# A change to a kernel

A Trainium2 kernel in Tile. Each change is traced through the code before it is run; then its result is given, and at the end why.

## The inputs

From the reference program:

~~~python
kernel_name = 'mk_prb_d2_jaxref_r8_7fa0b8'
~~~

The reference program's inputs, by name, type and shape:

~~~text
L0_attn_x: float32 [8, 512, 128]
L0_attn_Wk: float32 [128, 128]
L0_attn_Wq: float32 [128, 128]
L0_attn_Wv: float32 [128, 128]
L0_attn_Wo: float32 [128, 128]
L0_attn_bo: float32 [128]
L0_attn_kln_w: float32 [8]
L0_attn_kln_b: float32 [8]
L0_attn_qln_w: float32 [8]
L0_attn_qln_b: float32 [8]
L0_ffn_norm_gamma: float32 [128]
L0_ffn_slot_norm_gamma: float32 [128]
L0_ffn_slot_embeds: float32 [8, 64, 128]
L0_ffn_w1: float32 [8, 128, 512]
L0_ffn_b1: float32 [8, 512]
L0_ffn_w2: float32 [8, 512, 128]
L0_ffn_b2: float32 [8, 128]
L1_attn_w_q12: float32 [128, 256]
L1_attn_w_k12: float32 [128, 256]
L1_attn_w_v: float32 [128, 128]
L1_attn_lambda_q1: float32 [128]
L1_attn_lambda_k1: float32 [128]
L1_attn_lambda_q2: float32 [128]
L1_attn_lambda_k2: float32 [128]
L1_ffn_ln1_weight: float32 [128]
L1_ffn_ln1_bias: float32 [128]
L1_ffn_ln2_weight: float32 [128]
L1_ffn_ln2_bias: float32 [128]
L1_ffn_qkv_weight: float32 [256, 128]
L1_ffn_proj_weight: float32 [128, 128]
L1_ffn_router_weight: float32 [128, 8]
L1_ffn_moe_w1: float32 [8, 128, 512]
L1_ffn_moe_w2: float32 [8, 512, 128]
~~~

## The kernel

This version passes the check below. Parts that the changes do not touch are left out, as marked.

~~~python
import math
from contextlib import ExitStack
import concourse.bass as bass
import concourse.tile as tile
from concourse import mybir
from concourse.masks import make_identity
from concourse._compat import with_exitstack
F32 = mybir.dt.float32
I32 = mybir.dt.int32
U32 = mybir.dt.uint32
AF = mybir.ActivationFunctionType
ALU = mybir.AluOpType
AX = mybir.AxisListType
PSUM = bass.MemoryType.PSUM
DRAM = bass.MemoryType.DRAM
P = 128
EPS = 1e-5
NEG = -1.0e30
BIG = 3.0e38
@with_exitstack
def kernel_body(ctx: ExitStack, tc: tile.TileContext, a: dict, out: bass.AP):
    nc = tc.nc
    NB, T, D = a["L0_attn_x"].shape
    NI = T // P
    NT = NB * NI
    H, S = 16, 8
    G = H // 4
    NE, HID = 8, 512
    NHC = HID // P
    NS = 64
    NM = NE * NS // P
    HB = 4
    CAP = 1280
    NCT = CAP // P
    LAMBDA_INIT = 0.8
    W = D + 4
    FAR = 20000.0
    const = ctx.enter_context(tc.tile_pool(name="const", bufs=1))
    xpool = ctx.enter_context(tc.tile_pool(name="xpool", bufs=1))
    dram = ctx.enter_context(tc.tile_pool(name="dram", bufs=1, space=DRAM))
    small = ctx.enter_context(tc.tile_pool(name="small", bufs=3))
    ps = {}
    def psum_s(name):
        return ps["s"].tile([P, 2, 512], F32, tag="s", name=name)
    def psum_o(name, pool="o"):
        return ps[pool].tile([P, 512], F32, tag="o", name=name)
    def psum_t(name, pool="t"):
        return ps[pool].tile([P, 512], F32, tag="t", name=name)
    x_all = xpool.tile([P, NB, NI, D], F32, name="x_all")
    xn = xpool.tile([P, NB, NI, D], F32, name="xn")
# ... lines 51 to 55 left out
    wka = ffa.enter_context(tc.tile_pool(name="wkfa", bufs=2, side="right"))
    wkb = ffb.enter_context(tc.tile_pool(name="wkfb", bufs=2, side="right"))
    se = wkb.tile([P, NM, D], F32, name="se", bufs=1)
# ... lines 59 to 61 left out
    gcol = const.tile([P, 2], F32, name="gcol")
    for n, key in enumerate(("L0_ffn_norm_gamma", "L0_ffn_slot_norm_gamma")):
        nc.scalar.dma_start(out=gcol[:, n : n + 1], in_=a[key].unsqueeze(1))
    wqkv0 = const.tile([P, 3 * D], F32, name="wqkv0")
# ... lines 66 to 68 left out
    lnrow = const.tile([4, H, S], F32, name="lnrow")
# ... lines 70 to 73 left out
    wo0 = const.tile([P, D], F32, name="wo0")
    nc.sync.dma_start(out=wo0, in_=a["L0_attn_Wo"])
    w1_0 = wkb.tile([P, NE, HID], F32, name="w1_0", bufs=1)
    nc.sync.dma_start(out=w1_0, in_=a["L0_ffn_w1"].rearrange("e d h -> d e h"))
    w2_0 = wkb.tile([P, NE, NHC, D], F32, name="w2_0", bufs=1)
    nc.sync.dma_start(out=w2_0, in_=a["L0_ffn_w2"].rearrange("e (c p) d -> p e c d", p=P))
    b1c = wkb.tile([P, NE, NHC], F32, name="b1c", bufs=1)
    nc.sync.dma_start(out=b1c, in_=a["L0_ffn_b1"].rearrange("e (c p) -> p e c", p=P))
    b2c = wkb.tile([P, NM, D], F32, name="b2c", bufs=1)
# ... lines 83 to 87 left out
    def row_broadcast(ap, n, name):
        t = const.tile([P, n], F32, name=name)
        nc.sync.dma_start(out=t, in_=ap.unsqueeze(0).to_broadcast([P, n]))
        return t
    bo_bc = row_broadcast(a["L0_attn_bo"], D, "bo_bc")
    powers = const.tile([P, 2, NI], F32, name="powers")
    for n, v in enumerate((-0.5, -1.0)):
        nc.gpsimd.memset(powers[:, n], v)
    ident = const.tile([P, P], F32, name="ident")
    make_identity(nc, ident)
    cmask = const.tile([P, 512], F32, name="cmask")
# ... lines 99 to 103 left out
    def rsqrt(out_, in_, eps=EPS):
        if eps:
            nc.gpsimd.tensor_scalar(out=out_, in0=in_, scalar1=eps, scalar2=None, op0=ALU.add)
            in_ = out_
        nc.gpsimd.tensor_tensor(out=out_, in0=in_, in1=powers[:, 0, 0 : in_.shape[1]], op=ALU.pow)
    def newton_guess(y, v):
        nc.vector.tensor_scalar(
            out=y.bitcast(I32), in0=v.bitcast(I32), scalar1=-0.5, scalar2=1597463007.0,
            op0=ALU.mult, op1=ALU.add,
        )
    def transpose4(name, blocks, pool="t"):
        t = psum_t(name, pool)
        for k, blk in enumerate(blocks):
            nc.tensor.transpose(t[:, k * P : (k + 1) * P], blk, ident)
        return t
    xs = dram.tile([NE * CAP, W], F32, name="xs")
    l1p = {}
    def l1_load():
# ... lines 122 to 124 left out
        ):
            l1p[name] = const.tile([P, n], F32, name=name)
            nc.sync.dma_start(out=l1p[name], in_=a[key])
        cols = const.tile([P, 4], F32, name="cols")
# ... lines 129 to 131 left out
        lam = wkb.tile([P, 4, D], F32, name="lam", bufs=1)
# ... lines 133 to 137 left out
        wnat = wkb.tile([P, 3, D], F32, name="wnat", bufs=1)
# ... lines 139 to 146 left out
    def l1_fold():
        cols, lam, wnat = l1p["cols"], l1p["lam"], l1p["wnat"]
        lprod = wkb.tile([P, 2, D], F32, name="lprod", bufs=1)
        nc.gpsimd.tensor_tensor(out=lprod, in0=lam[:, 0:4:2], in1=lam[:, 1:4:2], op=ALU.mult)
        lsum = const.tile([P, 2], F32, name="lsum")
        nc.vector.tensor_reduce(out=lsum, in_=lprod, axis=AX.X, op=ALU.add)
        nc.scalar.activation(lsum, lsum, AF.Exp)
        nlam = const.tile([P, 1], F32, name="nlam")
# ... lines 155 to 158 left out
        qkvT = wkb.tile([P, 8, 32], F32, name="qkvT", bufs=1)
        nc.scalar.copy(qkvT.rearrange("p v c -> p (v c)"), t[:, : 2 * D])
        projT = const.tile([P, D], F32, name="projT")
# ... lines 162 to 166 left out
        sh = wkb.tile([P, 2, P], F32, name="sh", bufs=1)
# ... lines 168 to 172 left out
        bias = const.tile([P, 2 * D + NE], F32, name="bias")
        nc.scalar.copy(bias, pb[:, : 2 * D + NE])
        qkvw = const.tile([P, 2 * D], F32, name="qkvw")
        nc.vector.tensor_scalar(out=qkvw, in0=qkv2, scalar1=cols[:, 0:1], scalar2=None, op0=ALU.mult)
        wrw = const.tile([P, NE], F32, name="wrw")
        nc.vector.tensor_scalar(out=wrw, in0=l1p["wr"], scalar1=cols[:, 2:3], scalar2=None, op0=ALU.mult)
        l1p["projT"], l1p["bias"], l1p["qkvw"], l1p["wrw"] = projT, bias, qkvw, wrw
    def weave(*runs):
        runs = [list(r) for r in runs]
        while runs:
            for r in list(runs):
                if r[0] > 0:
                    r[0] -= 1
                elif next(r[1], "end") == "end":
                    runs.remove(r)
    fp = ExitStack()
    for k, n in (("s", 4), ("o", 2), ("t", 2)):
        ps[k] = fp.enter_context(tc.tile_pool(name=f"ps_{k}", bufs=n, space=PSUM))
    def in_order(start, end=None):
        free = mybir.DependencyInfo(mybir.DependencyClass.NoSync, mybir.DependencyReason.DATA)
        last = {}
        for ins in list(nc.cur_bb.bb.instructions)[start:end]:
            if ins.engine in engines:
                if ins.engine in last:
                    tc.add_manual_dep(ins, last[ins.engine], free, reason="order of the trace")
                last[ins.engine] = ins.name
    engines = (nc.tensor.engine, nc.vector.engine, nc.scalar.engine, nc.gpsimd.engine)
    mv_all = xpool.tile([P, NB, NI, 2], F32, name="mv_all")
    rs_all = xpool.tile([P, NB, 2, NI], F32, name="rs_all")
    def ln_rows(b):
        stt = small.tile([P, 4, 6], F32, tag="bn_st", name=f"st_x0_{b}")
        for i in range(NI):
            nc.vector.bn_stats(out=stt[:, i, :], in_=x_all[:, b, i])
            nc.vector.bn_aggr(out=mv_all[:, b, i, :], in_=stt[:, i, :])
    def ln_roots(b):
        rs, var = rs_all[:, b], mv_all[:, b, :, 1]
        nc.vector.tensor_scalar(out=rs[:, 0], in0=var, scalar1=EPS, scalar2=None, op0=ALU.add)
        nc.vector.scalar_tensor_tensor(
            out=rs[:, 1], in0=rs[:, 0], scalar=1e-24 / D, in1=var, op0=ALU.mult, op1=ALU.max
        )
        nc.gpsimd.tensor_tensor(
            out=rs, in0=rs, in1=powers[:, 0].unsqueeze(1).to_broadcast([P, 2, NI]), op=ALU.pow
        )
    def ln_apply0(b, n, out_):
        for i in range(NI):
            nc.vector.tensor_scalar(
                out=out_[:, i], in0=x_all[:, b, i], scalar1=mv_all[:, b, i, 0:1], scalar2=rs_all[:, b, n, i : i + 1],
                op0=ALU.subtract, op1=ALU.mult,
            )
    snT = wka.tile([P, NE * NS], F32, name="snT", bufs=1)
    sn = wkb.tile([P, NM, D], F32, name="sn", bufs=1)
    def slots_norm():
        ss = small.tile([P, 4], F32, tag="ss", name="ss_sn")
        for c in range(NM):
            nc.scalar.activation(sn[:, c], se[:, c], AF.Square, accum_out=ss[:, c : c + 1])
        nc.vector.tensor_scalar(out=ss, in0=ss, scalar1=1e-24, scalar2=1.0 / D, op0=ALU.max, op1=ALU.mult)
        ri = small.tile([P, 4], F32, tag="ri", name="ri_sn")
        rsqrt(ri, ss, 0.0)
        return ri
    def slots_in(ri):
        for c in range(NM):
            nc.vector.tensor_scalar(
                out=sn[:, c], in0=se[:, c], scalar1=ri[:, c : c + 1], scalar2=None, op0=ALU.mult
            )
        nc.vector.tensor_tensor(out=gcol[:, 1:2], in0=gcol[:, 0:1], in1=gcol[:, 1:2], op=ALU.mult)
        t = transpose4("snT_p", [sn[:, c] for c in range(NM)])
        nc.scalar.activation(snT, t, AF.Identity, scale=gcol[:, 1:2])
    ff = {}
    def soft(u, k, lhs, rhs, half):
        if k == 0:
            ff["sm", u] = small.tile([P, 4], F32, tag="sm", name=f"sm_{u}")
        for k in (k, k + 1):
            lg = psum_t(f"lg_{u}_{k}", half)
            nc.tensor.matmul(lg, lhsT=lhs(k), rhs=rhs, start=True, stop=True)
            nm = small.tile([P, 1], F32, tag="nm", name=f"nm_{u}_{k}")
            nc.vector.tensor_reduce(out=nm, in_=lg, axis=AX.X, op=ALU.max, negate=True)
            ff["ex", u, k] = ex = wka.tile([P, T], F32, tag="ex", name=f"ex_{u}_{k}", bufs=7)
            nc.scalar.activation(ex, lg, AF.Exp, bias=nm, accum_out=ff["sm", u][:, k : k + 1])
    def xn2_in(b):
        ff["xn2", b] = xn2 = wkb.tile([P, NI, D], F32, tag="xn2", name=f"xn2_{b}", bufs=3)
        ln_apply0(b, 1, xn2)
    def dispatch(b):
        u = f"d{b}"
        def start():
            t = transpose4(f"xn2T_p{b}", [ff["xn2", b][:, i] for i in range(NI)])
            ff["xn2T", b] = xn2T = wka.tile([P, T], F32, tag="xn2T", name=f"xn2T_{b}", bufs=NB)
            nc.scalar.copy(xn2T, t)
        def logits(k):
            soft(u, k, lambda c: snT[:, c * P : (c + 1) * P], ff["xn2T", b], "s")
        def scale(k):
            rd = small.tile([P, 2], F32, tag="rd", name=f"rd_{b}_{k}")
            nc.vector.reciprocal(rd, ff["sm", u][:, k : k + 2])
            for c in (k, k + 1):
                ex = ff["ex", u, c]
                nc.vector.tensor_scalar(
                    out=ex, in0=ex, scalar1=rd[:, c - k : c - k + 1], scalar2=None, op0=ALU.mult
                )
        def turn(k):
            if k == 0:
                ff["disp"] = wkb.tile([P, NI, NE * NS], F32, tag="disp", name=f"disp_{b}", bufs=1)
            for c in (k, k + 1):
                t = transpose4(f"dt_{b}_{c}", [ff["ex", u, c][:, i * P : (i + 1) * P] for i in range(NI)])
                nc.scalar.copy(ff["disp"][:, :, c * P : (c + 1) * P], t.rearrange("p (i m) -> p i m", i=NI))
        def end():
            r0 = b // HB
            if b % HB == 0:
                ff["slT", r0] = wkb.tile([P, NE, HB, NS], F32, tag="slT", name=f"slT_{r0}")
# ... lines 280 to 289 left out
    def combine(b, pool="s"):
        u = f"c{b}"
        def logits(k):
            xn2T = ff["xn2T", b]
            soft(u, k, lambda i: xn2T[:, i * P : (i + 1) * P], snT, pool)
        def turn(k):
            if k == 0:
                ff["comb", b] = wka.tile([P, NM, T], F32, tag="comb", name=f"comb_{b}")
                ff["rc", b] = rc = small.tile([P, NI], F32, tag="rc", name=f"rc_{b}")
                nc.vector.reciprocal(rc, ff["sm", u])
            for i in (k, k + 1):
                t = transpose4(f"ct_{b}_{i}", [ff["ex", u, i][:, c * P : (c + 1) * P] for c in range(NM)])
                (nc.vector.tensor_copy if i % 2 else nc.scalar.copy)(
                    ff["comb", b][:, :, i * P : (i + 1) * P], t.rearrange("p (c n) -> p c n", c=NM)
                )
        def end():
            pf = psum_o(f"pf_{b}") if pool == "s" else psum_t(f"pf_{b}")
            for i in range(NI):
# ... lines 308 to 319 left out
        last = None
        ds = [b for kind, b in todo if kind is dispatch]
        made = {}
        def rows_of(b):
            if b is not None and ("xn2", b) not in ff:
                xn2_in(b)
        def begin(b):
            if b is not None and b not in made:
                rows_of(b)
                made[b] = dispatch(b)
                made[b][0]()
        def after_(b):
            n = ds.index(b) + 1 if b in ds else len(ds)
            return ds[n] if n < len(ds) else None
# ... lines 334 to 361 left out
    def slot_ffn(r0):
        slT = ff["slT", r0]
        ff["eo", r0] = eo = wka.tile([P, NM, HB, D], F32, tag="eo", name=f"eo_{r0}")
        def up(e):
            hT = wkb.tile([P, NHC, HB * NS], F32, tag="hT", name=f"hT_{r0}_{e}", bufs=4)
# ... lines 367 to 404 left out
    def chain(*gens):
        for g in gens:
            yield from g
    def pause(n):
        for _ in range(n):
            yield
    def rest_in():
        for b in range(3, NB):
            ln_rows(b)
            yield
            ln_roots(b)
            yield
    def late_in(bs):
        for b in bs:
            ln_apply0(b, 0, xn[:, b])
            yield
            nc.gpsimd.tensor_tensor(
                out=x_all[:, b], in0=x_all[:, b], in1=bo_bc.unsqueeze(1).to_broadcast([P, NI, D]), op=ALU.add
            )
            yield
    first = len(nc.cur_bb.bb.instructions)
    warm = psum_o("warm")
    for _ in range(5):
# ... lines 428 to 430 left out
    ri = slots_norm()
# ... lines 432 to 443 left out
    def attention_in():
        wm = const.tile([P, 2 * H], F32, name="wm")
# ... lines 446 to 451 left out
        rows = const.tile([P, H], F32, name="rows")
# ... lines 453 to 460 left out
        jrow = const.tile([P, 4], F32, name="jrow")
        nc.vector.tensor_reduce(out=jrow, in_=rows.rearrange("p (r j) -> p j r", r=4), axis=AX.X, op=ALU.add)
        jone = const.tile([P, 4], F32, name="jone")
# ... lines 464 to 466 left out
        lnc = const.tile([P, 4], F32, name="lnc")
# ... lines 468 to 473 left out
        kw = const.tile([P, 4], F32, name="kw")
        nc.vector.tensor_scalar(out=kw, in0=jrow, scalar1=lnc[:, 2:3], scalar2=None, op0=ALU.mult)
        kb = const.tile([P, 4], F32, name="kb")
# ... lines 477 to 481 left out
    for _ in jobs([(combine, 0), (dispatch, 6), (combine, 1), (dispatch, 7)]):
# ... lines 483 to 486 left out
    sput = const.tile([P, 2, NT], U32, name="sput")
    place = const.tile([P, NT], F32, name="place")
    tri = const.tile([P, P], F32, name="tri")
    ones = const.tile([P, P], F32, name="ones")
    rev = const.tile([P, NI, NE], F32, name="rev")
    seen = const.tile([P, NE], F32, name="seen")
# ... lines 493 to 509 left out
    class Between:
        def __getattr__(self, op):
            def run(*args, **kw):
                n = max(math.prod(v.shape[1:]) for v in (*args, *kw.values()) if isinstance(v, bass.AP))
                room[0] -= 0.1 + 0.001 * n
                return getattr(nc.vector, op)(*args, **kw)
            return run
    dve = Between()
    spare = [0.0]
    class Beside:
        def __getattr__(self, op):
            def run(out_, in_, *args, **kw):
                spare[0] -= 0.17 + 0.0008 * math.prod(out_.shape[1:])
                return getattr(nc.scalar, op)(out_, in_, *args, **kw)
            return run
    act = Beside()
    def ln_stats(name, rows):
        stt = small.tile([P, 4, 6], F32, tag="bn_st", name=f"st_{name}")
        mv = small.tile([P, 4, 2], F32, tag="bn_mv", name=f"mv_{name}")
# ... lines 529 to 533 left out
        rs = small.tile([P, 4], F32, tag="bn_rs", name=f"rs_{name}")
        rsqrt(rs, mv[:, :, 1])
        nmr = small.tile([P, 4], F32, tag="nmr", name=f"nmr_{name}")
# ... lines 537 to 540 left out
    def ln_apply(outs, rows, rs, nmr):
        for k, (o, r) in enumerate(zip(outs, rows)):
            act.activation(o, r, AF.Identity, bias=nmr[:, k : k + 1], scale=rs[:, k : k + 1])
            yield 1, "act"
    passed = set()
    PRODS, BEHIND = 4, 1
    def after(what, s_):
        while s_ >= 0 and (what, s_) not in passed:
            yield 1, ""
    def lead(s_):
        wk, qkv = lw["wk"], lw["qkv"]
        n = s_ + 1
        def wt(tag, shape, **kw):
            return wk.tile([P] + shape, F32, tag=f"l_{tag}", name=f"l_{tag}_{s_}", **kw)
# ... lines 555 to 558 left out
        r2 = small.tile([P, 4], F32, tag="r2", name=f"r2_{s_}")
# ... lines 560 to 566 left out
        for ip in range(NI // 2):
            pq = psum_t(f"pqkv_{s_}_{ip}")
            for k in range(2):
                i = 2 * ip + k
                nc.tensor.matmul(
                    pq[:, k * 256 : (k + 1) * 256], lhsT=xnT[:, s_, i * P : (i + 1) * P], rhs=l1p["qkvw"],
                    start=True, stop=True,
                )
            for k in range(2):
# ... lines 576 to 583 left out
        yield from after("sc", s_ - 1)
        sc = wt("sc", [NI * H, NB])
        q = qkv[:, s_, :, :, 0:2].rearrange("p i v r s -> p (i v) r s")
        def of(t, c):
            return qkv[:, t, :, :, c].rearrange("p i v s -> p (i v) s").unsqueeze(2).to_broadcast([P, NI * H2, 2, S])
        def prod(kind, t):
            return wt("prod", [NI * H2, 2, S], bufs=PRODS)
        def sum_q(t, pr):
            dve.tensor_reduce(
                out=sc[:, :, t], in_=pr.rearrange("p x r s -> p (x r) s"), axis=AX.X, op=ALU.add
            )
        behind = []
        for t in range(n):
            pr = prod("q", t)
            nc.gpsimd.tensor_tensor(out=pr, in0=of(t, 2), in1=q, op=ALU.mult)
            behind.append((t, pr))
            if len(behind) > BEHIND:
# ... lines 601 to 623 left out
        behind = []
# ... lines 625 to 675 left out
        def rtile(name, shape=(NI, NE)):
            return small.tile([P] + list(shape), F32, tag=f"r_{name}", name=f"r_{name}_{s_}", bufs=1)
        def over_e(t):
            return t.unsqueeze(2).to_broadcast([P, NI, NE])
# ... lines 680 to 742 left out
        at_ = rtile("at", (2, NI))
# ... lines 744 to 754 left out
        late = rtile("late", (2, NI))
# ... lines 756 to 763 left out
        for i in range(NI):
            m = s_ * NI + i
            for k in range(2):
# ... lines 767 to 772 left out
                tc.add_manual_dep(put.ins, l1p["fill"].ins.name, sync, reason="zeros come first")
# ... lines 774 to 777 left out
    with ExitStack() as at:
        pads = at.enter_context(tc.tile_pool(name="pads", bufs=1, reuse_waits="tile"))
        wkp = at.enter_context(tc.tile_pool(name="wkp", bufs=1, reuse_waits="tile"))
        PW = S + 1
        def v_of(t):
            return t[:, :, PW:].rearrange("p i (h z w) -> p i h z w", z=2, w=PW)[:, :, :, 0]
        vpads, mcols = [], []
        for n in range(3):
            t = pads.tile([P, NI, PW * (2 * H + 1)], F32, name=f"vpad{n}")
# ... lines 787 to 789 left out
        for n in range(4):
            t = pads.tile([P, NI, P], F32, name=f"mcol{n}")
# ... lines 792 to 794 left out
        NG = NI * 2 * H
        ORDER = (0, 2, 1, 3)
        st = {}
        def newton_step(name, eng, y, v):
            z = small.tile(list(y.shape), F32, tag="nw_z", name=f"nwz_{name}", bufs=2)
            eng.tensor_tensor(out=z, in0=y, in1=y, op=ALU.mult)
            eng.tensor_tensor(out=z, in0=z, in1=v, op=ALU.mult)
            eng.tensor_scalar(out=z, in0=z, scalar1=-0.5, scalar2=1.5, op0=ALU.mult, op1=ALU.add)
            eng.tensor_tensor(out=y, in0=y, in1=z, op=ALU.mult)
        def prep_xT(b):
            t = transpose4(f"xnT_{b}", [xn[:, b, i] for i in range(NI)])
            st["xnT", b] = wkp.tile([P, T], F32, tag="xnT", name=f"xnT_{b}")
            act.copy(st["xnT", b], t)
            st["qk", b] = wkp.tile([P, NI, 2 * H, S], F32, tag="qk", name=f"qk_{b}")
        def prep_qkv(b, i):
# ... lines 810 to 815 left out
            if i == 0:
                st["sq", b] = wkp.tile([P, NG, S], F32, tag="sq", name=f"sq_{b}")
# ... lines 818 to 824 left out
        def prep_var(b):
            s2 = small.tile([P, NG], F32, tag="s2", name=f"s2_{b}", bufs=2)
            dve.tensor_reduce(out=s2, in_=st["sq", b], axis=AX.X, op=ALU.add)
            nc.vector.tensor_scalar(out=s2, in0=s2, scalar1=1.0 / S, scalar2=EPS, op0=ALU.mult, op1=ALU.add)
            y = small.tile([P, NG], F32, tag="nw_y", name=f"nwy_{b}", bufs=2)
            newton_guess(y, s2)
            st["s2", b], st["rs", b] = s2, y
        def prep_rs(b, k):
            newton_step(f"{b}_{k}", nc.gpsimd if b else nc.vector, st["rs", b], st["s2", b])
        def prep_norm(b, n):
            rs = st["rs", b].rearrange("p (i h) -> p i h", i=NI)[:, :, n * H : (n + 1) * H]
            qk = st["qk", b][:, :, n * H : (n + 1) * H, :]
            (nc.gpsimd if b else nc.vector).tensor_tensor(
                out=qk, in0=qk, in1=rs.unsqueeze(3).to_broadcast([P, NI, H, S]), op=ALU.mult
            )
        def prep_T(b, n):
            qk = st["qk", b]
            t = transpose4(
                f"{'qk'[n]}T_p{b}", [qk[:, i, n * H : (n + 1) * H].rearrange("p h s -> p (h s)") for i in range(NI)]
            )
            if n == 0:
                st["qT", b] = wkp.tile([P, T], F32, tag="qT", name=f"qT_{b}", bufs=2)
                act.activation(st["qT", b], t, AF.Identity, bias=lnc[:, 1:2], scale=lnc[:, 0:1])
            else:
                st["kTp", b] = t
        def prep_k(b, j):
            k = wkp.tile([P, T], F32, tag="kj", name=f"kj_{b}_{j}", bufs=9)
            act.activation(k, st["kTp", b], AF.Identity, bias=kb[:, j : j + 1], scale=kw[:, j : j + 1])
            st["k", b, j] = k
        PREP = {
# ... lines 855 to 871 left out
        MSUB = ((3,), (2,), (1, 0))
        ESUB = ((0,), (1,), (2, 3))
        def m_head(g, k, r):
# ... lines 875 to 887 left out
            for i in MSUB[k]:
                w = (i + 1) * P
                junk = wk.tile([P, T], F32, tag="junk", name=f"junk_{g}_{i}_{r}", bufs=1)
# ... lines 891 to 896 left out
        def q2_make(b, half):
            t = transpose4(f"mT_{b}_{half}", [mcols[2 * (b % 2) + half][:, i] for i in range(NI)])
            q2 = wk.tile([P, T], F32, tag="q2", name=f"q2_{b}_{half}", bufs=3)
            dve.tensor_tensor(out=q2, in0=t, in1=st["qT", b], op=ALU.add)
            st["q2", b, half] = q2
        def e_head(g, k, r):
            b, j = g // G, ORDER[g % G]
            rr = slice(32 * r, 32 * r + 32)
            if r == 0:
                st["pt", g, k] = wke.tile([P, 4, T], F32, tag="pt", name=f"pt_{g}_{k}", bufs=3)
# ... lines 907 to 916 left out
        def e_mask(g, k):
            pt = st["pt", g, k].rearrange("p r (z w) -> p r z w", z=2)
            n = len(ESUB[k])
            nc.gpsimd.affine_select(
                out=pt[:, :, :n, :P], in_=pt[:, :, :n, :P], pattern=[[0, 4], [0, n], [1, P]],
                compare_op=ALU.is_ge, fill=0.0, base=0, channel_multiplier=-1,
            )
# ... lines 924 to 938 left out
        def out_copy(h):
            osb = wke.tile([P, T], F32, tag="osb", name=f"osb_{h}", bufs=1)
            act.copy(osb, st["po", h])
            st["osb", h] = osb
        def out_att(h):
            b, j = h // 2, ORDER[2 * (h % 2)]
            if h % 2 == 0:
                st["att", b] = wke.tile([P, NI, D], F32, tag="att", name=f"att_{b}")
            osb = st["osb", h]
            t = transpose4(f"ot_{h}", [osb[:, i * P : (i + 1) * P] for i in range(NI)])
            t4 = t.rearrange("p (x q) -> p x q", q=32)[:, :, : 2 * PW].rearrange("p x (z w) -> p x z w", z=2)
            rec = small.tile([P, 4 * NI, 2], F32, tag="rec", name=f"rec_{h}")
            dve.reciprocal(rec, t4[:, :, :, S])
            dve.tensor_tensor(
                out=st["att", b].rearrange("p i (r z j s) -> p (i r) z j s", r=4, z=2, j=2)[:, :, :, j],
                in0=t4[:, :, :, 0:S], in1=rec.unsqueeze(3).to_broadcast([P, 4 * NI, 2, S]), op=ALU.mult,
            )
        def out_T(b):
            t = transpose4(f"attT_{b}", [st["att", b][:, i] for i in range(NI)])
            st["attT", b] = wke.tile([P, T], F32, tag="attT", name=f"attT_{b}", bufs=1)
            act.copy(st["attT", b], t)
        def out_x(b):
            pw = psum_t(f"pw_{b}")
            for i in range(NI):
                nc.tensor.matmul(
                    pw[:, i * D : (i + 1) * D], lhsT=st["attT", b][:, i * P : (i + 1) * P], rhs=wo0,
                    start=True, stop=True,
                )
            dve.tensor_tensor(
                out=x_all[:, b], in0=pw.rearrange("p (i d) -> p i d", i=NI), in1=x_all[:, b], op=ALU.add
            )
        AHEAD = 8
        N3 = 3 * NB * G
        fp.close()
        ps["t"] = at.enter_context(tc.tile_pool(name="ps_t0", bufs=7, space=PSUM))
        ps["o"] = at.enter_context(tc.tile_pool(name="ps_o0", bufs=1, space=PSUM))
        wk = at.enter_context(tc.tile_pool(name="wk0", bufs=2, reuse_waits="tile"))
        po_all = psum_o("po")
        nc.vector.memset(po_all, 0.0)
        def last_combine(b):
            return combine(b, "t")
        rest = jobs([(last_combine, b) for b in range(4, NB)])
        pieces = [lambda piece=piece: piece(0) for piece in PREP.values()]
        for what in "pcppppcpcpppcpcpccppppp":
            if what == "c":
                next(rest)
            else:
                pieces.pop(0)()
        routing_in()
        ascale = D ** (-0.25)
        OUT = (1.0 - LAMBDA_INIT) * math.sqrt(D)
        dd = {}
        EARLY = (0,)
        def home(b, tag, shape, name, i=0, **kw):
            if b not in EARLY:
                return lw["wka"].tile(shape, F32, tag=tag, name=name, **kw)
            if tag == "ex1":
                t = wkp.tile([P, NG, S], F32, tag="sq", name=name) if i % 2 == 0 else wkp.tile([P, NI, 2 * H, S], F32, tag="qk", name=name).rearrange("p i h s -> p (i h) s")
                return t.rearrange("p (k a) s -> p k (a s)", k=2)
            if tag == "dT":
                return mcols[1 + i % 3].rearrange("p i c -> p (i c)")
            if tag == "po":
                return mcols[0].rearrange("p i c -> p (i c)")
            if tag == "sqj1":
                return wk.tile([P, T], F32, tag="junk", name=name, bufs=1)[:, :D]
            t = wkp.tile([P, T], F32, tag="kj", name=name, bufs=9)
            return t.rearrange("p (i d) -> p i d", i=NI) if len(shape) == 3 else t
        def diff_qk(b):
            for n, (w, c) in enumerate((("wq1", 0), ("wk1", 0), ("wq1", 1), ("wk1", 1))):
                pq = psum_t(f"pqk_{b}_{n}")
                nc.tensor.matmul(pq, lhsT=l1p[w][:, c * D : (c + 1) * D], rhs=xnT[:, b], start=True, stop=True)
                dd["qk", b, n] = o = home(b, f"qk1_{n}", [P, T], f"qk1_{b}_{n}")
                nc.scalar.activation(o, pq, AF.Identity, scale=ascale if w == "wq1" else 1.0)
                yield
        def diff_v(b):
            pv = psum_t(f"pv1_{b}")
            for i in range(NI):
                nc.tensor.matmul(
                    pv[:, i * D : (i + 1) * D], lhsT=xnT[:, b, i * P : (i + 1) * P], rhs=l1p["wv1"], start=True, stop=True
                )
            dd["v", b] = v = home(b, "v1", [P, NI, D], f"v1_{b}")
            nc.scalar.copy(v.rearrange("p i d -> p (i d)"), pv)
        def diff_scores(b, i):
            u = f"{b}_{i}"
            nm = small.tile([P, 2], F32, tag="nm", name=f"nm1_{u}")
            dd["ex", b, i] = ex = home(b, "ex1", [P, 2, T], f"ex1_{u}", i, bufs=4)
            if i == 0:
                dd["sm", b] = small.tile([P, NI, 2], F32, tag="sm1", name=f"sm1_{b}")
            sm = dd["sm", b][:, i]
            for k in range(2):
                sc = psum_t(f"s1_{u}_{k}", "d" if b not in EARLY else "t")
                nc.tensor.matmul(
                    sc, lhsT=dd["qk", b, 2 * k][:, i * P : (i + 1) * P], rhs=dd["qk", b, 2 * k + 1],
                    start=True, stop=True,
                )
                nc.vector.tensor_reduce(out=nm[:, k : k + 1], in_=sc, axis=AX.X, op=ALU.max, negate=True)
                nc.scalar.activation(ex[:, k, :], sc, AF.Exp, bias=nm[:, k : k + 1], accum_out=sm[:, k : k + 1])
                yield
        def diff_both(b, i):
            u = f"{b}_{i}"
            ex, sm = dd["ex", b, i], dd["sm", b][:, i]
            cc = small.tile([P, 1], F32, tag="cc", name=f"cc1_{u}")
            nc.vector.reciprocal(cc, sm[:, 1:2])
            nc.vector.scalar_tensor_tensor(
                out=cc, in0=sm[:, 0:1], scalar=l1p["nlam"], in1=cc, op0=ALU.mult, op1=ALU.mult
            )
            nc.vector.scalar_tensor_tensor(
                out=ex[:, 0, :], in0=ex[:, 1, :], scalar=cc, in1=ex[:, 0, :], op0=ALU.mult, op1=ALU.add
            )
        def diff_T(b, i):
            ex = dd["ex", b, i]
            t = transpose4(f"dT_p{b}_{i}", [ex[:, 0, c * P : (c + 1) * P] for c in range(NI)])
            dd["dT", b, i] = dT = home(b, "dT", [P, T], f"dT_{b}_{i}", i, bufs=3)
            nc.scalar.copy(dT, t)
        def diff_out(b, i):
            if i == 0:
                dd["po", b] = home(b, "po", [P, T], f"po1_{b}") if b in EARLY else psum_o(f"po1_{b}")
                dd["ss", b] = small.tile([P, NI], F32, tag="ss1", name=f"ss1_{b}")
            dT, ss = dd["dT", b, i], dd["ss", b]
            to = dd["po", b][:, i * D : (i + 1) * D]
            po = psum_t(f"po1_{b}_{i}")[:, :D] if b in EARLY else to
            for c in range(NI):
                nc.tensor.matmul(
                    po, lhsT=dT[:, c * P : (c + 1) * P], rhs=dd["v", b][:, c], start=(c == 0), stop=(c == NI - 1),
                )
            if b in EARLY:
                nc.vector.tensor_copy(to, po)
            junk = home(b, "sqj1", [P, D], f"sqj1_{b}_{i}")
            nc.scalar.activation(junk, po, AF.Square, scale=1.0 / OUT, accum_out=ss[:, i : i + 1])
            if i == NI - 1:
                dd["ri", b] = ri = small.tile([P, NI], F32, tag="ri1", name=f"ri1_{b}")
                sm0 = dd["sm", b][:, :, 0]
                nc.gpsimd.tensor_scalar(out=ri, in0=sm0, scalar1=D * EPS / OUT**2, scalar2=None, op0=ALU.mult)
                nc.gpsimd.tensor_tensor(out=ri, in0=ri, in1=sm0, op=ALU.mult)
                nc.gpsimd.tensor_tensor(out=ri, in0=ri, in1=ss, op=ALU.add)
                rsqrt(ri, ri, 0.0)
        def diff_end(b):
            po, ri = dd["po", b], dd["ri", b]
            for i in range(NI):
                nc.vector.scalar_tensor_tensor(
                    out=x_all[:, b, i], in0=po[:, i * D : (i + 1) * D], scalar=ri[:, i : i + 1],
                    in1=x_all[:, b, i], op0=ALU.mult, op1=ALU.add,
                )
            store(b)
        def diff(bs):
            us = [(b, i) for b in bs for i in range(NI)]
            yield from diff_qk(bs[0])
            diff_v(bs[0])
            yield
            yield from diff_scores(*us[0])
            yield from diff_scores(*us[1])
            diff_both(*us[0])
            yield from diff_scores(*us[2])
            more = diff_qk(bs[1]) if len(bs) > 1 else iter(())
            for m, (b, i) in enumerate(us):
                diff_T(b, i)
                if m + 1 < len(us):
                    diff_both(*us[m + 1])
                if i == 1 and b - 1 in bs:
                    diff_end(b - 1)
                yield
                if m + 3 < len(us):
                    yield from diff_scores(*us[m + 3])
                if m > 0:
                    diff_out(*us[m - 1])
                yield
                if i == 1 and b + 1 in bs:
                    diff_v(b + 1)
                    yield
                if i == 2 and b + 2 in bs:
                    more = diff_qk(b + 2)
                for _ in range((1, 0, 1, 2)[i] if m else 4):
                    if next(more, "end") != "end":
                        yield
            diff_out(*us[-1])
            yield
            diff_end(bs[-1])
        out_rows = out.rearrange("b t d -> (b t) d")
        bases = []
        def store(b):
            bases.append(
                nc.sync.dma_start(out=out[b].rearrange("(i p) d -> p i d", p=P), in_=x_all[:, b]).ins.name
            )
        early = diff(EARLY)
        leads = []
        ROOM = 0.8
        SPARE, CAPA = 0.5, 1.0
        def step_leads(slot_, pe_free, pool_free, more):
            room[0] = min(room[0] + more, more)
            spare[0] = min(spare[0] + more * SPARE, CAPA * more)
            for r in list(leads):
                if slot_ < r[1] or (r[2] == "pe" and not pe_free) or (r[2] == "pool" and not pool_free):
                    continue
                if r[2] == "dve" and room[0] <= 0 or r[2] == "act" and spare[0] <= 0:
                    continue
                if r[2] == "pool":
                    pool_free = False
                nxt = next(r[0], None)
                if nxt is None:
                    leads.remove(r)
                else:
                    r[1], r[2] = slot_ + nxt[0], nxt[1]
        for e_ in range(-AHEAD, N3 + 4):
            m_ = e_ + AHEAD
            if e_ == 0:
                for _ in rest:
                    pass
                ffa.close()
                lw["wk"] = l1.enter_context(tc.tile_pool(name="wkl", bufs=1, side="right", reuse_waits="tile"))
                lw["qkv"] = lw["wk"].tile([P, NB, NI, H2, 4, S], F32, name="l_qkv")
                wke = at.enter_context(tc.tile_pool(name="wke0", bufs=2, reuse_waits="tile"))
            ge, ke = e_ // 3, e_ % 3
            gm, km = m_ // 3, m_ % 3
            if e_ < 0:
                for n in range(4):
                    m_head(gm, km, n)
            for n in range(4):
# ... lines 1156 to 1162 left out
                if n == 1:
                    if m_ >= 7 and (m_ - 7) % 6 == 0 and m_ - 7 < N3:
                        u = (m_ - 7) // 6
                        q2_make(u // 2, u % 2)
                    if ge > 0 and ge % G == 0 and ke == 2:
                        out_T(ge // G - 1)
                    if ge >= G and ge % G == 1 and ke == 0:
                        out_x(ge // G - 1)
                        leads.append([lead(ge // G - 1), 4 * e_ + 4, ""])
                if n == 3:
                    if ke == 1 and ge % 2 == 0 and 0 < ge <= NB * G:
                        out_att(ge // 2 - 1)
                if e_ < 0:
                    next(rest, None)
                if e_ >= N3 - 8:
                    next(early, None)
                step_leads(4 * e_ + n, n == 1, n < 3, ROOM)
            if 0 <= e_ < N3:
                e_mask(ge, ke)
            if 0 <= e_ - 1 < N3:
                av((e_ - 1) // 3, (e_ - 1) % 3)
                if (e_ - 1) % 6 == 5:
                    out_copy((e_ - 1) // 6)
        for _ in early:
            pass
        in_order(first)
    with ExitStack() as l1b:
        df = ExitStack()
        for k, n in (("d", 3), ("o", 2), ("t", 3)):
            ps[k] = df.enter_context(tc.tile_pool(name=f"ps_{k}1", bufs=n, space=PSUM, reuse_waits="tile"))
        wpool = l1b.enter_context(tc.tile_pool(name="wpool", bufs=1, reuse_waits="tile"))
        w1_1 = wpool.tile([P, NE, HID], F32, name="w1_1")
        nc.sync.dma_start(out=w1_1, in_=a["L1_ffn_moe_w1"].rearrange("e d h -> d e h"))
        w2_1 = wpool.tile([P, NE, NHC, D], F32, name="w2_1")
        nc.sync.dma_start(out=w2_1, in_=a["L1_ffn_moe_w2"].rearrange("e (c p) d -> p e c d", p=P))
        cols = l1p["cols"]
        lw["wka"] = l1b.enter_context(tc.tile_pool(name="wka", bufs=2, reuse_waits="tile"))
        slot_ = 4 * (N3 + 4)
        tail = len(nc.cur_bb.bb.instructions)
        run = diff(range(len(EARLY), NB))
        going = True
        while going or leads:
            going = next(run, "end") != "end"
            for _ in range(1):
                step_leads(slot_, True, True, 9.0)
                slot_ += 1
        in_order(tail)
        l1.close()
        df.close()
        for k, n in (("s", 2), ("o", 2), ("t", 2)):
            ps[k] = l1b.enter_context(tc.tile_pool(name=f"ps_{k}2", bufs=n, space=PSUM, reuse_waits="tile"))
        wk = l1b.enter_context(tc.tile_pool(name="wkm", bufs=2))
        backs = [[]]
        for e in range(NE):
            xe = wk.tile([P, NCT, W], F32, tag="xe", name=f"xe_{e}", bufs=3)
            get = nc.sync.dma_start(out=xe, in_=xs[e * CAP : (e + 1) * CAP].rearrange("(c p) d -> p c d", p=P))
            for name in puts:
                tc.add_manual_dep(get.ins, name, sync, reason="any token may be in this expert's slots")
            first = small.tile([P, NCT], F32, tag="first", name=f"first_{e}", bufs=2)
# ... lines 1222 to 1224 left out
            wt_ = small.tile([P, NCT], F32, tag="wt", name=f"wt_{e}", bufs=2)
            nc.vector.tensor_tensor(out=wt_, in0=first, in1=xe[:, :, D + 1], op=ALU.mult)
            nc.vector.tensor_tensor(out=wt_, in0=wt_, in1=xe[:, :, D], op=ALU.add)
            to = small.tile([P, NCT], U32, tag="to", name=f"to_{e}", bufs=4)
            nc.vector.tensor_scalar(out=to, in0=xe[:, :, D + 2], scalar1=FAR, scalar2=None, op0=ALU.add)
            es = wk.tile([P, NCT, D], F32, tag="es", name=f"es_{e}", bufs=4)
            backs.append([])
            for c0 in range(0, NCT, 4):
# ... lines 1233 to 1235 left out
                xeT = wk.tile([P, T], F32, tag="xeT", name=f"xeT_{e}_{c0}")
# ... lines 1237 to 1239 left out
                hT = wk.tile([P, NHC, T], F32, tag="hTm", name=f"hTm_{e}_{c0}")
                for hp in range(NHC // 2):
                    ph = psum_s(f"phm_{e}_{c0}_{hp}")
                    for k in range(2):
                        hc = 2 * hp + k
                        nc.tensor.matmul(
                            ph[:, k, :w], lhsT=w1_1[:, e, hc * P : (hc + 1) * P], rhs=xeT[:, :w], start=True, stop=True
                        )
                    nc.scalar.activation(hT[:, 2 * hp : 2 * hp + 2, :w], ph[:, :, :w], AF.Gelu)
                pe = psum_o(f"pem_{e}_{c0}")
# ... lines 1250 to 1255 left out
                for k in range(n):
# ... lines 1257 to 1261 left out
                    back = nc.gpsimd.indirect_dma_start(
                        out=out_rows, out_offset=bass.IndirectOffsetOnAxis(ap=to[:, c : c + 1], axis=0),
                        in_=es[:, c], in_offset=None, bounds_check=NB * T - 1, oob_is_err=False,
                        compute_op=ALU.add,
                    )
                    tc.declare_no_dep(back.ins, group=f"backs{e}", reason="an expert's rows differ")
                    tc.add_to_no_dep_group(f"backs{e}", back.ins)
                    for name in backs[e] if e else bases:
                        tc.add_manual_dep(back.ins, name, sync, reason="a row is read and written by each addition")
                    backs[e + 1].append(back.ins.name)
_INS = [
    "L0_attn_x", "L0_attn_Wk", "L0_attn_Wq", "L0_attn_Wv", "L0_attn_Wo", "L0_attn_bo", "L0_attn_kln_w",
# ... lines 1274 to 1279 left out
_OUTS = [((8, 512, 128), "float32")]
def kernel(**inputs):
# ... lines 1282 to 1288 left out
    for name in _INS:
        v = _np.ascontiguousarray(inputs[name])
        arrays[f"in_{name}_dram"] = v
        aps[name] = nc.dram_tensor(
# ... lines 1293 to 1295 left out
    for i, (shape, dtype) in enumerate(_OUTS):
        dt = _mybir.dt.from_np(_np.dtype(dtype))
        outs.append(nc.dram_tensor(f"out_{i}_dram", shape, dt, kind="ExternalOutput").ap())
# ... lines 1299 to 1303 left out
~~~

## The check

Each version is built for the chip and then run in the instruction-level simulator with its race detector on. The run must end, and the outputs must be finite and agree with the reference within bounds. A version can fail by a data race, a semaphore race, a deadlock, NaN or inf, wrong values, a read of memory that it has not written, or a refusal by the build. The simulator fills memory that was never written with NaN and refuses most reads of bytes that still belong to an earlier tile. Tile gives a tile its slot at its first write; tiles of one tag take their slots in the order in which the code first writes them, while other ready work may be reordered; a deadlock over slots is found when the kernel is built.

## Change 1, to the kernel above

~~~diff
--- before.py
+++ after.py
@@ -1123,7 +1123,7 @@
         leads = []
         ROOM = 0.8
         SPARE, CAPA = 0.5, 1.0
-        def step_leads(slot_, pe_free, pool_free, more):
+        def step_leads(slot_, pe_free, pool_free, more, longest=9):
             room[0] = min(room[0] + more, more)
             spare[0] = min(spare[0] + more * SPARE, CAPA * more)
             for r in list(leads):
@@ -1137,7 +1137,7 @@
                 if nxt is None:
                     leads.remove(r)
                 else:
-                    r[1], r[2] = slot_ + nxt[0], nxt[1]
+                    r[1], r[2] = slot_ + min(nxt[0], longest), nxt[1]
         for e_ in range(-AHEAD, N3 + 4):
             m_ = e_ + AHEAD
             if e_ == 0:
@@ -1174,8 +1174,9 @@
                         out_att(ge // 2 - 1)
                 if e_ < 0:
                     next(rest, None)
-                if e_ >= N3 - 8:
-                    next(early, None)
+                if e_ >= N3 - 10:
+                    if n % 2 == 0:
+                        next(early, None)
                 step_leads(4 * e_ + n, n == 1, n < 3, ROOM)
             if 0 <= e_ < N3:
                 e_mask(ge, ke)
@@ -1204,7 +1205,7 @@
         while going or leads:
             going = next(run, "end") != "end"
             for _ in range(1):
-                step_leads(slot_, True, True, 9.0)
+                step_leads(slot_, True, True, 9.0, 2)
                 slot_ += 1
         in_order(tail)
         l1.close()
~~~

### Trace

1. Diff, hunk by hunk.
 - `step_leads` gains `longest=9`.
 - `r[1]` becomes `slot_ + min(nxt[0], longest)`, which alters only when a lead resumes.
 - `early` is advanced from `e_ >= N3 - 10`, and only for even `n`. It touches tags `kj`, `sq`, `qk`, `junk`, the `mcols` tiles, tags `nm`, `sm1`, `cc`, `ss1` and `ri1` of `small`, and PSUM tag `t` of `ps_t0` (7 banks).
 - The tail call passes `longest` = 2.

2. Sizes: NB = 8, G = 4, so N3 = 96 and AHEAD = 8. Before, `early` began at e_ = 88 with four calls per trip. Now it begins at 86 with two, at n = 0 and 2. By e_ = 99 that is 28 calls, and `for _ in early: pass` drains the rest.

3. Does the earlier start overwrite `mcols` that attention still needs? `diff(EARLY)` yields 4 times for `diff_qk`, once after `diff_v`, and 6 times for scores 0, 1 and 2. Call 12 therefore makes the first `dT`, at e_ = 91, n = 2. The last `q2_make` has m_ = 97, so e_ = 89. It is traced before the first overwrite.

4. Do the `kj` tiles come too soon? The 32 `prep_k` tiles precede five early ones with bufs=9. The early ones are numbers 32 to 36 and replace 23 to 27, which belong to batches 5 and 6. Batch 6 scores end at e_ = 83. Lines of `m_head` and `PREP` are left out, but batch 7's last group starts in `m_head` at e_ = 85, before call 1. No fault shows here.

5. Is the single slot of `sq` and `qk` safe under the new spacing? `home` puts `ex1_0_1` and `ex1_0_3` both in `qk` of `wkp`, `bufs=1`. The Exp of scores 3 cannot write until `diff_T(0, 1)` has read `ex1_0_1`. Yet scores 3 is traced before `diff_T(0, 1)`, and `in_order(first)` fixes each engine in `engines` to trace order. So ScalarE stands at that Exp until TensorE reaches those transposes. TensorE must get there with no further ScalarE result.

6. Calls around it: call 12 `diff_T(0)`; call 13 scores 3, k = 0; call 14 scores 3, k = 1; call 15 only yields (`m > 0` is false); call 16 `diff_T(1)`.
 - Old places: e_ = 91, n = 0, 1, 2, 3.
 - New places: e_ = 92 n = 0, e_ = 92 n = 2, e_ = 93 n = 0, e_ = 93 n = 2.

7. What does TensorE need in between? Part of `e_head` is left out. Its printed part shows a `pt` of `[P, 4, T]` filled per `r`, with `ESUB` widths of 512 columns at ke = 0 and 384 at ke = 2. A matmul output stays within one bank of 512 fp32, as the Trainium skill's PSUM page states, so each `r` needs its own bank. `po_all` holds the only `o` bank, so those banks are of tag `t`. Exponentials are ScalarE work, per the skill's ScalarE page, so ScalarE frees them.

8. Old count from the blocked Exp: `s1_0_3_0`, head n = 1, `s1_0_3_1`, heads n = 2 and 3, `out_att`'s `ot_14`, then `dT_p0_1`. That is seven tiles for seven slots, and it fits. `ot_14` reads the `osb` copied at the end of e_ = 90, ahead of the block.

9. New count: `s1_0_3_0`; heads of e_ = 92 at n = 1 and 2; `s1_0_3_1`; head n = 3; heads of e_ = 93 at n = 0 and 1. That is seven tiles, all waiting on ScalarE Exps at or behind the blocked one. The head at e_ = 93, n = 2 is the eighth and `dT_p0_1` the ninth. No slot can come free. TensorE waits for a `t` bank, ScalarE waits for the `qk` slot, and that slot waits for TensorE.

10. The earlier window, for `ex1_0_2` in `sq`: call 10 is at e_ = 90 n = 2, call 12 at e_ = 91 n = 2. Tiles: `s1_0_2_0`, head n = 3, head n = 0, `s1_0_2_1`, heads n = 1 and 2, then `dT_p0_0`. That is exactly seven, so it passes unless a lead takes a bank at e_ = 91, n = 1, which is the only `pe_free` place. Whether it does rests on lines left out.

11. Does `longest` harm? The `after` waits yield 1, below both caps. Pacing never replaces a data dependency or `after`, and trace order within a lead is kept. At the tail a cap of 2 only packs leads closer; lines left out prevent a full slot count there.

12. Ranking: the cycle of step 9 arises from trace order and slot counts, so it belongs to every schedule and would be met when the kernel is built, before any value is computed. The remaining doubt is the unseen body of `e_head`. The forecast is a deadlock over the PSUM `t` slots.

Verdict before the run: it deadlocks (chance of passing: 9 in 100).

### Result

The version deadlocked.

~~~text
DeadlockException: Deadlock detected!
Tile ex1_0_3_7849 (needed by I-7853, InstActivation from kernel.py::1035) is waiting for a slot of tag 'qk' of pool 'wkp' (bufs=1); all of that tag's slots are held by ex1_0_1_7717.
Tile z2T_p4_7898 (needed by I-7899, InstMatmult from kernel.py::117) is waiting for a slot of tag 't' of pool 'ps_t0' (bufs=7); all of that tag's slots are held by s1_0_3_0_7850, s1_0_3_1_7868, se_30_2_1_7857, se_30_2_2_7864, se_30_2_3_7879, se_31_0_0_7890, se_31_0_1_7895.
If the tiles on a line above must be live at the same time, raise bufs= for their tag or give some of them another tag.
  line 1300, in kernel: with _tile.TileContext(nc) as tc:
~~~

## Trying a fix

Step 9 found it: `ex1_0_3` waits for the `qk` slot of `ex1_0_1`, and its seven `ps_t0` tiles are the message's; the eighth is `z2T_p4`, a lead's. `if n % 2 == 0:` spreads calls 13 to 16 too widely; a repair must close them up.

~~~diff
--- before.py
+++ after.py
@@ -1176,5 +1176,5 @@
                     next(rest, None)
                 if e_ >= N3 - 10:
-                    if n % 2 == 0:
+                    if n % 2 == 0 or e_ >= N3 - 4:
                         next(early, None)
                 step_leads(4 * e_ + n, n == 1, n < 3, ROOM)
~~~

Calls 1 to 12 stay put. Calls 13 to 16 fall on the four `n` of e_ = 92, so the tiles are `s1_0_3_0`, `se_30_2_1`, `s1_0_3_1`, `se_30_2_2`, `se_30_2_3` and `dT_p0_1`: six for seven slots, with no `ot_` tile there. The earlier window was already passed. A later fault may have been hidden, above all in the tail, where `longest` = 2 packs leads whose bodies are left out; that is the main doubt. Chance of passing: 77 in 100.

The patched version passed the check.

The run confirms that the closer calls remove the deadlock, not each count; it was not run on a chip. The patch cures the fault, giving up the spacing from e_ = 92 on. "must close them up" is false: a second `qk` slot, if SBUF has room, would also remove this wait (not run). "a lead's" rests on left-out lines, and the six tiles omit any lead's at n = 1. "bodies are left out" is false: `lead` is partly printed.

## Why change 1 failed

The rule comes from the code and the message: where each engine keeps trace order, the release of a slot must not lie behind work that needs more slots than its tag has, when those slots cannot come free before that release.

Before the change, one `early` call per `n` kept the span from the waiting Exp to its releasing transposes within e_ = 91, where step 8's count fits.

On a chip. The build stops while the instructions are being ordered, so no program exists and nothing reaches a chip.

The trace in hindsight. The forecast was right, and by the real cause. Steps 5 to 9 decided it: the one `qk` slot, the trace order, and the seven `t` tiles.

Step 9 is false in "The head at e_ = 93, n = 2 is the eighth and `dT_p0_1` the ninth": the eighth is `z2T_p4`, a transpose not in the printed lines, likely from the lead for batch 4 at the `pe_free` place n = 1. That makes the head at least ninth and `dT_p0_1` at least tenth. The head alone would also have locked it (not run).

Step 2 is false in "drains the rest": `diff(EARLY)` yields 22 times, so call 23, at e_ = 97, n = 0, ends it and nothing is left to drain. The forecast does not rest on this.

Step 7 inferred the `se` banks from the printed part of `e_head`, the lines that take them being left out; the message confirms them. Step 10's doubt closes: the patched version leaves calls 10 to 12 in place and passed. It also keeps `longest` = 2 at the tail, so step 11's claim that this does no harm held in that run.

To carry over. When calls of a generator are spread wider in a trace that pins each engine's order, recount the tiles that are taken and cannot be freed between a write that waits for a slot and the read that frees that slot, leads included, against their tag's `bufs`.
